# Rescheduling the end of the windowed-attention phase: projection parts, layer-norm statistics, last pairs' matmul order and PE filler work

A Trainium2 kernel in raw Bass, reviewed for correctness before it was run.

## The reference

~~~python
import numpy as np
import jax
import jax.numpy as jnp
def _softmax(x, axis=-1):
    return jax.nn.softmax(x, axis=axis)
def _gelu(x):
    return jax.nn.gelu(x, approximate=True)
def _silu(x):
    return jax.nn.silu(x)
def _sigmoid(x):
    return jax.nn.sigmoid(x)
def _layernorm(x, axis=-1, eps=1e-05):
    m = jnp.mean(x, axis=axis, keepdims=True)
    v = jnp.var(x, axis=axis, keepdims=True)
    return (x - m) / jnp.sqrt(v + eps)
def _scatter_add(tgt, idx, src, axis=0):
    return tgt.at[idx].add(src)
def _segment_sum(src, seg, n):
    return jax.ops.segment_sum(src, seg, n)
kernel_name = 'mk_perceiver_d1_seqx_r4_1a2707'
def setup_inputs(seed: int=0):
    np.random.seed(seed)
    _w = jnp.asarray
    def _rec_inputs():
        import jax
        import jax.numpy as jnp
        _rk = jax.random.key(seed)
        x = -0.0002928 + 1 * jax.random.normal(jax.random.fold_in(_rk, 1), (4, 256, 256), jnp.float32)
        _lenS = 256 - jax.random.randint(jax.random.fold_in(_rk, 7), (4,), 0, max(1, 256 // 4) + 1, jnp.int32)
        _lenS2 = 4096 - jax.random.randint(jax.random.fold_in(_rk, 8), (4,), 0, max(1, 4096 // 4) + 1, jnp.int32)
        _ctx_768P = jax.random.normal(jax.random.fold_in(_rk, 11), (4, 16, 192), jnp.float32)
        _ctx_768c = jax.random.dirichlet(jax.random.fold_in(_rk, 511), 0.3 * jnp.ones((16,), jnp.float32), (4, 4096))
        _ctx_768t = jnp.einsum('bsk,bkd->bsd', _ctx_768c, _ctx_768P)
        _ctx_768t = _ctx_768t * jax.lax.rsqrt(jnp.mean(jnp.square(_ctx_768t)) + 1e-12) * 0.953939
        ctx_768 = 2.09791e-05 + 1.00001 * (_ctx_768t + 0.3 * jax.random.normal(jax.random.fold_in(_rk, 611), (4, 4096, 192), jnp.float32))
        return (x, ctx_768)
    x, ctx_768 = _rec_inputs()
    def _L0_xattn_setup():
        import jax, jax.numpy as jnp
        import numpy as np
        N_HEADS = 16
        EMBED_DIM = 256
        CROSS_DIM = 192
        HEAD_DIM = EMBED_DIM // N_HEADS
        key = jax.random.key(seed)
        ks = jax.random.split(key, 12)
        B, SQ, SKV = (2, 512, 512)
        s_in = 1.0 / np.sqrt(EMBED_DIM)
        s_cross = 1.0 / np.sqrt(CROSS_DIM)
        return {'x': jax.random.normal(ks[0], (B, SQ, EMBED_DIM), jnp.float32), 'y': jax.random.normal(ks[1], (B, SKV, CROSS_DIM), jnp.float32), 'wq': jax.random.normal(ks[2], (EMBED_DIM, EMBED_DIM), jnp.float32) * s_in, 'bq': jax.random.normal(ks[3], (EMBED_DIM,), jnp.float32) * s_in, 'wk': jax.random.normal(ks[4], (EMBED_DIM, CROSS_DIM), jnp.float32) * s_cross, 'bk': jax.random.normal(ks[5], (EMBED_DIM,), jnp.float32) * s_cross, 'wv': jax.random.normal(ks[6], (EMBED_DIM, CROSS_DIM), jnp.float32) * s_cross, 'bv': jax.random.normal(ks[7], (EMBED_DIM,), jnp.float32) * s_cross, 'wo': jax.random.normal(ks[8], (EMBED_DIM, EMBED_DIM), jnp.float32) * s_in, 'bo': jax.random.normal(ks[9], (EMBED_DIM,), jnp.float32) * s_in}
    _L0_xattn_all = _L0_xattn_setup()
    _L0_xattn_in = {k: v for k, v in _L0_xattn_all.items() if k in ('wq', 'bq', 'wk', 'bk', 'wv', 'bv', 'wo', 'bo')}
    del _L0_xattn_all
    def _L0_attn_setup():
        import jax, jax.numpy as jnp
        import numpy as np
        B, L, D = (2, 512, 256)
        H = 16
        HD = D // H
        WINDOW = 64
        def _window_mask(seq_len, window_size, dtype):
            half = window_size // 2
            i = jnp.arange(seq_len)[:, None]
            j = jnp.arange(seq_len)[None, :]
            allowed = jnp.abs(i - j) <= half
            return jnp.where(allowed, jnp.zeros((), dtype), jnp.asarray(-jnp.inf, dtype))
        key = jax.random.key(seed)
        k1, k2, k3 = jax.random.split(key, 3)
        s = 0.02
        return {'x': jax.random.normal(k1, (B, L, D), dtype=jnp.float32), 'w_qkv': jax.random.normal(k2, (D, 3 * D), dtype=jnp.float32) * s, 'b_qkv': jnp.zeros((3 * D,), dtype=jnp.float32), 'w_out': jax.random.normal(k3, (D, D), dtype=jnp.float32) * s, 'b_out': jnp.zeros((D,), dtype=jnp.float32)}
    _L0_attn_all = _L0_attn_setup()
    _L0_attn_in = {k: v for k, v in _L0_attn_all.items() if k in ('w_qkv', 'b_qkv', 'w_out', 'b_out')}
    del _L0_attn_all
    def _L0_ffn_setup():
        import jax, jax.numpy as jnp
        import numpy as np
        D_MODEL = 256
        D_HIDDEN = 1024
        NUM_BANKS = 16
        NUM_SELECTED = 2
        key = jax.random.key(seed)
        ks = jax.random.split(key, 7)
        s = 0.02
        return {'tensor': jax.random.normal(ks[0], (4, 256, D_MODEL), dtype=jnp.float32), 'Wr': jax.random.normal(ks[1], (D_MODEL, NUM_BANKS), dtype=jnp.float32) * s, 'br': jnp.zeros((NUM_BANKS,), dtype=jnp.float32), 'W1': jax.random.normal(ks[2], (NUM_BANKS, D_MODEL, D_HIDDEN), dtype=jnp.float32) * s, 'b1': jnp.zeros((NUM_BANKS, D_HIDDEN), dtype=jnp.float32), 'W2': jax.random.normal(ks[3], (NUM_BANKS, D_HIDDEN, D_MODEL), dtype=jnp.float32) * s, 'b2': jnp.zeros((NUM_BANKS, D_MODEL), dtype=jnp.float32)}
    _L0_ffn_all = _L0_ffn_setup()
    _L0_ffn_in = {k: v for k, v in _L0_ffn_all.items() if k in ('Wr', 'br', 'W1', 'b1', 'W2', 'b2')}
    del _L0_ffn_all
    return {'x': x, 'ctx_768': ctx_768, 'L0_xattn_wq': _L0_xattn_in['wq'], 'L0_xattn_bq': _L0_xattn_in['bq'], 'L0_xattn_wk': _L0_xattn_in['wk'], 'L0_xattn_bk': _L0_xattn_in['bk'], 'L0_xattn_wv': _L0_xattn_in['wv'], 'L0_xattn_bv': _L0_xattn_in['bv'], 'L0_xattn_wo': _L0_xattn_in['wo'], 'L0_xattn_bo': _L0_xattn_in['bo'], 'L0_attn_w_qkv': _L0_attn_in['w_qkv'], 'L0_attn_b_qkv': _L0_attn_in['b_qkv'], 'L0_attn_w_out': _L0_attn_in['w_out'], 'L0_attn_b_out': _L0_attn_in['b_out'], 'L0_ffn_Wr': _L0_ffn_in['Wr'], 'L0_ffn_br': _L0_ffn_in['br'], 'L0_ffn_W1': _L0_ffn_in['W1'], 'L0_ffn_b1': _L0_ffn_in['b1'], 'L0_ffn_W2': _L0_ffn_in['W2'], 'L0_ffn_b2': _L0_ffn_in['b2']}
def reference(x, ctx_768, L0_xattn_wq, L0_xattn_bq, L0_xattn_wk, L0_xattn_bk, L0_xattn_wv, L0_xattn_bv, L0_xattn_wo, L0_xattn_bo, L0_attn_w_qkv, L0_attn_b_qkv, L0_attn_w_out, L0_attn_b_out, L0_ffn_Wr, L0_ffn_br, L0_ffn_W1, L0_ffn_b1, L0_ffn_W2, L0_ffn_b2):
    import jax
    import jax.numpy as jnp
    def _L0_xattn_ref(x, y, wq, bq, wk, bk, wv, bv, wo, bo):
        import jax, jax.numpy as jnp
        import numpy as np
        N_HEADS = 16
        EMBED_DIM = 256
        CROSS_DIM = 192
        HEAD_DIM = EMBED_DIM // N_HEADS
        B, SQ, E = x.shape
        q = x @ wq.T + bq
        k = y @ wk.T + bk
        v = y @ wv.T + bv
        q = q.reshape(B, SQ, N_HEADS, HEAD_DIM).transpose(0, 2, 1, 3)
        k = k.reshape(B, -1, N_HEADS, HEAD_DIM).transpose(0, 2, 1, 3)
        v = v.reshape(B, -1, N_HEADS, HEAD_DIM).transpose(0, 2, 1, 3)
        scale = 1.0 / jnp.sqrt(jnp.asarray(HEAD_DIM, x.dtype))
        score = jnp.einsum('bhqd,bhkd->bhqk', q, k) * scale
        attn = jax.nn.softmax(score, axis=-1)
        out = jnp.einsum('bhqk,bhkd->bhqd', attn, v)
        out = out.transpose(0, 2, 1, 3).reshape(B, SQ, E)
        return out @ wo.T + bo
    def _L0_attn_ref(x, w_qkv, b_qkv, w_out, b_out):
        import jax, jax.numpy as jnp
        import numpy as np
        B, L, D = (2, 512, 256)
        H = 16
        HD = D // H
        WINDOW = 64
        def _window_mask(seq_len, window_size, dtype):
            half = window_size // 2
            i = jnp.arange(seq_len)[:, None]
            j = jnp.arange(seq_len)[None, :]
            allowed = jnp.abs(i - j) <= half
            return jnp.where(allowed, jnp.zeros((), dtype), jnp.asarray(-jnp.inf, dtype))
        b, l, d = x.shape
        qkv = x @ w_qkv + b_qkv
        qkv = qkv.reshape(b, l, 3, H, HD)
        q = jnp.transpose(qkv[:, :, 0], (0, 2, 1, 3))
        k = jnp.transpose(qkv[:, :, 1], (0, 2, 1, 3))
        v = jnp.transpose(qkv[:, :, 2], (0, 2, 1, 3))
        scale = 1.0 / np.sqrt(HD)
        scores = jnp.einsum('bhqd,bhkd->bhqk', q, k) * scale
        scores = scores + _window_mask(l, WINDOW, scores.dtype)[None, None]
        attn = jax.nn.softmax(scores, axis=-1)
        out = jnp.einsum('bhqk,bhkd->bhqd', attn, v)
        out = jnp.transpose(out, (0, 2, 1, 3)).reshape(b, l, d)
        return out @ w_out + b_out
    def _L0_ffn_ref(tensor, Wr, br, W1, b1, W2, b2):
        import jax, jax.numpy as jnp
        import numpy as np
        D_MODEL = 256
        D_HIDDEN = 1024
        NUM_BANKS = 16
        NUM_SELECTED = 2
        logits = jnp.einsum('bsd,de->bse', tensor, Wr) + br
        probs = jax.nn.softmax(logits, axis=-1)
        topv, topi = jax.lax.top_k(probs, NUM_SELECTED)
        gate = jnp.sum(jax.nn.one_hot(topi, NUM_BANKS, dtype=tensor.dtype) * topv[..., None], axis=-2)
        h = jax.nn.relu(jnp.einsum('bsd,edh->bseh', tensor, W1) + b1)
        y = jnp.einsum('bseh,ehm->bsem', h, W2) + b2
        out = jnp.einsum('bse,bsem->bsm', gate, y)
        return out
    x = x + _L0_xattn_ref(_layernorm(x, axis=-1), ctx_768, L0_xattn_wq, L0_xattn_bq, L0_xattn_wk, L0_xattn_bk, L0_xattn_wv, L0_xattn_bv, L0_xattn_wo, L0_xattn_bo)
    x = x + _L0_attn_ref(_layernorm(x, axis=-1), L0_attn_w_qkv, L0_attn_b_qkv, L0_attn_w_out, L0_attn_b_out)
    x = x + _L0_ffn_ref(_layernorm(x, axis=-1), L0_ffn_Wr, L0_ffn_br, L0_ffn_W1, L0_ffn_b1, L0_ffn_W2, L0_ffn_b2)
    return x
_drawn_inputs = setup_inputs
def setup_inputs(seed=0):
    import zlib
    import numpy as np
    out = dict(_drawn_inputs(seed))
    spreads = {'L0_attn_b_qkv': (0.0, 0.292),
     'L0_attn_b_out': (0.0, 0.1),
     'L0_ffn_br': (0.0, 0.525),
     'L0_ffn_b1': (0.0, 0.8),
     'L0_ffn_b2': (0.0, 0.618)}
    factors = {'L0_xattn_bq': 4.875,
     'L0_xattn_bk': 8.0,
     'L0_ffn_Wr': 2.726,
     'L0_ffn_W1': 3.652,
     'L0_ffn_W2': 2.954}
    for name, (base, spread) in spreads.items():
        noise = np.random.default_rng([zlib.crc32(name.encode()), seed]).standard_normal(out[name].shape)
        drawn = base * np.exp(spread * noise) if base else spread * noise
        out[name] = jnp.asarray(drawn.astype(out[name].dtype))
    for name, factor in factors.items():
        out[name] = (out[name] * factor).astype(out[name].dtype)
    return out
~~~

## The kernel before

This version passed the check below.

Parts that the change does not touch are left out, as marked.

~~~python
from contextlib import ExitStack
import numpy as np
import concourse.bass as bass
from concourse import mybir
F32 = mybir.dt.float32
BF16 = mybir.dt.bfloat16
F32R = mybir.dt.float32r
U32 = mybir.dt.uint32
I32 = mybir.dt.int32
ACT = mybir.ActivationFunctionType
ALU = mybir.AluOpType
AX_X = mybir.AxisListType.X
P = 128
BATCH, SEQ, EMB = 4, 256, 256
KV, CTX = 4096, 192
HEADS, HD = 16, 16
TOK = BATCH * SEQ
TT = TOK // P
BT = SEQ // P
KE = EMB // P
CB = CTX // 64
GH = 4
GROUPS = BATCH * HEADS // GH
NG = HEADS // GH
KT = KV // P
CH = 512
NCH = KV // CH
VW = HD + 1
NEG, NP = 2 * HD, 3
STK = 3 * HD + NP
K_AT, Q_AT = (0, HD, NEG + NP), (0, HD, NEG + NP)
K_PART, Q_PART = (0, 0, 1), (0, 1, 0)
QSCALE = 1.0 / HD ** 0.5
EPS = 1e-5
ROOT_BITS = float(0x5F3759DF)
INVERSE_BITS = float(0x7EF311C7)
HALF = 32
WIN = P + HALF
BANKS, HID, NSEL = 16, 1024, 2
HC = HID // P
H = P // 2
FULL, SPLIT = 17, 7
TILES = FULL + SPLIT
LAST = GROUPS - 1
PAIRS = BATCH * NG
RING, XRING, YRING = 6, 5, 3
LATE = 2
PLACES = 2 * TILES
ORDER = [0, 1] + [t for _s in range(SPLIT - 1) for t in (2 * _s + 2, 2 * _s + 3, FULL + _s)] + [FULL - 3, TILES - 1, FULL - 2, FULL - 1]
LOADS = [(2 * _t + _h, _j) for _j, _t in enumerate(ORDER) for _h in range(1 if _t < FULL else 2)]
# ... lines 51 to 56 left out
STEPS = GROUPS * KT
LEAD = 36
FIRST_QUADS = 4
SLOTS, SLOT_OFF = 14, 6
DUOS = GROUPS * NCH // 2
FIRST_DUO = 2 * (FIRST_QUADS - 1)
NW = 4
EARLY_FROM = 4
FIRST_MAX2 = (STEPS - 3, STEPS - 1)
FIRST_V = 4
CLOSE_AT, INVERSE_AT = 2, 14
WIDE = PAIRS - 2
LEAD_JOBS = [("v", 0, 4), ("v", 0, 5), ("turn1", 0), ("turn1", 1), ("v", 0, 6), ("q", 0), ("k", 2), ("v", 0, 7),
             ("q", 1), ("v", 0, 8), ("v", 0, 9), ("k", 3), ("v", 0, 10),
             ("v", 0, 11)]
LEAD_SIZE = {"v": (3, 512), "turn1": (1, 896), "q": (4, 768), "k": (3, 1024)}
PER_STEP = 770
# ... lines 74 to 84 left out
LEAD_PIECES, FIRST_AT = lead_pieces()
FIRST_AT.update((2 * j - 23, [("v", 0, j)]) for j in range(12, KT // 2))
ONES_AT = {-33: 0, -27: 2, -21: 4}
S_BANKS = (0, 2)
T3_BANKS = (4, 5, 0, 1)
BACK_BANK = 1
L3_BANKS = (2, 3)
B2_BANKS = (6, 7, 0, 1)
M_BANKS = (4, 5, 6)
LEAD_BANKS = (4, 6)
W_BANKS = (4, 5, 6)
X_BANK, O_BANK = 6, 7
TOK_BANKS = (X_BANK, 0)
# ... lines 98 to 103 left out
BLOCKS = [(0, 1, _p) for _p in range(NCH // 2)] + [
    (_b, _hp, _p) for _b in range(1, BATCH) for _hp in range(NG // 2) for _p in range(NCH // 2)]
BLOCK_NO = {block: q for q, block in enumerate(BLOCKS)}
def block_step(q):
    return 6 + 8 * q if q < NCH // 2 else 43 + 16 * (q - NCH // 2)
BLOCK_AT = {block_step(_q): _q for _q in range(len(BLOCKS))}
HIGH_AT = {block_step(_q) + 5: _q for _q in range(len(BLOCKS))}
LOW_AT = {block_step(_q) + 7: _q for _q in range(len(BLOCKS))}
CTX_AT = {block_step(BLOCK_NO[_b - 1, 1, _p]) + 9: (_b, _p) for _b in range(1, BATCH) for _p in range(NCH // 2)}
SPLIT_AT = {block_step(BLOCK_NO[_b - 1, 1, _p]) + 24: (_b, _p) for _b in range(1, BATCH) for _p in range(NCH // 2)}
SPLIT_AT.update({-6: (0, 0), 1: (0, 1), 11: (0, 2), 19: (0, 3)})
WK_AT, WV_AT = -7, 33
SPLIT_AT.update({WK_AT: "wk", WV_AT: "wv"})
SPLIT_NO = {SPLIT_AT[n]: i for i, n in enumerate(sorted(SPLIT_AT))}
# ... lines 118 to 134 left out
S_JOBS = [("k", 0)] + [("v", 0, _j) for _j in range(FIRST_V)] + [("k", 1)]
for _n in range(-LEAD, STEPS):
    S_JOBS += ([("s", _n)] if _n >= 0 else []) + side_jobs(_n)
S_NO = {job: n for n, job in enumerate(S_JOBS)}
# ... lines 139 to 142 left out
def weighing():
    plan, waiting = {}, []
    for n in range(STEPS + 2):
        waiting += [n - 2] if n >= 2 else []
        kinds = {job[0] for job in side_jobs(n)} if n < STEPS else set()
        after = {job[0] for job in side_jobs(n + 1)} if n + 1 < STEPS else set()
        put_off = n < STEPS and len(waiting) < 2 and kinds & {"kk", "v"} and not ("neg" in kinds or after & {"kk", "v"})
        if LAST * KT + EARLY_FROM <= n < LAST * KT + EARLY_FROM + 20:
            put_off = n % 2 == 0 and len(waiting) < 2
# ... lines 152 to 154 left out
WEIGHED = weighing()
def v_tiles(j):
    p, i = divmod(j, CH // P)
    return 8 * p + i, 8 * p + CH // P + i
def slot(chunk):
    return (chunk + SLOT_OFF) % SLOTS
OUT2_AT = {10: 0, 13: 1}
LAST_OUT_AT = 4
PARTS = {1: ("turn", 2), 2: ("q", 2), 3: ("k", 2), 4: ("out", 3), 5: ("v", 2), 7: ("turn", 3), 8: ("q", 3), 9: ("k", 3),
         10: ("out", 0), 11: ("v", 3), 13: ("out", 1)}
PART_SIZE = {"turn": 1, "q": KE, "k": KE, "v": BT, "out": 1}
BY_ACT, BY_DVE, IN_HALVES = ("turn", "k", "v"), ("turn", "q", "out"), ("turn", "q", "k", "v")
def parts_done(upto, kinds):
    return sum(PART_SIZE[kind] for i, (kind, _) in PARTS.items() if i <= upto and kind in kinds)
INVERSE2_AT = {5: 0, 9: 1, 10: 2, 11: 3, 13: 4, 15: 5}
STATS2_AT = {12: range(0, 2), 15: range(2, 4)}
CUBE = 0.375 ** 0.5
class Space:
    def __init__(self, nc, at):
        self.nc, self.at = nc, at
    def tile(self, name, shape, dt=F32):
        n = int(np.prod(shape))
# ... lines 177 to 185 left out
def build(nc, a, out, scratch):
    ctx = ExitStack()
    with ctx:
        def semaphore(name):
            return ctx.enter_context(nc.semaphore(name))
        def semaphores(*names):
            return [semaphore(n) for n in names]
        psum = ctx.enter_context(nc.psum_tensor("psum", [P, 8 * CH], F32))
# ... lines 194 to 199 left out
        def neg_bank2(p):
            return bank(W_BANKS[2] if p == PAIRS - 1 else O_BANK)[:, SEQ:2 * SEQ]
        sp_all = Space(nc, (nc.sbuf_base + 31) // 32 * 32)
        x = sp_all.tile("x", (TT, EMB))
        identf = sp_all.tile("identf", (P,))
        identb = sp_all.tile("identb", (P,), BF16)
        stats = sp_all.tile("stats", (TT, 6))
        mv = sp_all.tile("mv", (TT, 2))
        rstd = sp_all.tile("rstd", (TT,))
        var = sp_all.tile("var", (TT,))
        sq = sp_all.tile("sq", (TT,))
        half_var = sp_all.tile("half_var", (TT,))
        o_raw = sp_all.tile("o_raw", (SEQ,))
        o_close = sp_all.tile("o_close", (KE, SEQ))
        total = sp_all.tile("total", (SEQ,))
        inverse = sp_all.tile("inverse", (SEQ,))
        kept = sp_all.at
        s1 = Space(nc, kept)
        keys = s1.tile("keys", (2, SLOTS, CH), F32R)
        after_first = kept + (SLOTS + NCH) * CH * 4
        ctx_lo = Space(nc, s1.at).tile("ctx_lo", (NCH // 2, CB * CH), F32R)
        ctx_in = s1.tile("ctx_in", (NCH // 2, CB * CH))
        key_high = s1.tile("key_high", (2, CH), F32R)
        key_low = s1.tile("key_low", (2, CH), F32R)
        key_f = key_low.bitcast(F32)
        ctx_hi = s1.tile("ctx_hi", (NCH // 2, CB * CH), F32R)
        after_k = s1.at
        vals = s1.tile("vals", (KT, HEADS * VW))
        vals_of = vals.rearrange("p t (h w) -> p t h w", w=VW)
        wts_at = s1.at
        wts = [s1.tile(f"wts{i}", (GH * SEQ,)) for i in range(NW)]
        queries = [s1.tile(f"queries{i}", (2, SEQ), F32R) for i in range(3)]
        first_q = Space(nc, after_k - 2 * KE * TOK * 4)
        query_high = first_q.tile("query_high", (KE, TOK), F32R)
        query_low = first_q.tile("query_low", (KE, TOK), F32R)
        band = Space(nc, s1.at).tile("band", (2, WIN))
        wk = s1.tile("wk", (NG, CB * 64))
        wqkv_hi = Space(nc, s1.at).tile("wqkv_hi", (KE, 3 * EMB), F32R)
        wk_hi = s1.tile("wk_hi", (CB, NG * 64), F32R)
        wk_lo = s1.tile("wk_lo", (CB, NG * 64), F32R)
        banded = Space(nc, s1.at).tile("banded", (8, WIN))
        wv_lo = Space(nc, s1.at).tile("wv_lo", (CB, EMB), F32R)
        wv = s1.tile("wv", (CB, EMB))
        wv_hi = s1.tile("wv_hi", (CB, EMB), F32R)
        wq_at = s1.at
        wq = s1.tile("wq", (KE, EMB))
        error = s1.tile("error", (SEQ,))
        bk = s1.tile("bk", (NG,))
        bk_two = s1.tile("bk_two", (NG // 2,))
        bq = s1.tile("bq", (KE,))
        bo_bc = s1.tile("bo_bc", (EMB,))
        part_max = [s1.tile(f"part_max{i}", (GH * 2, NCH)) for i in range(2)]
        neg_max = s1.tile("neg_max", (GH * 2,))
        neg_rest = s1.tile("neg_rest", (GH * 2,))
        neg_parts = s1.tile("neg_parts", (GH * 2, NP), BF16)
        wo = s1.tile("wo", (KE, EMB))
        bv = s1.tile("bv", (KE,))
        otmp = Space(nc, wq_at).tile("otmp", (BT, EMB))
        xn1 = Space(nc, wts_at - TT * EMB * 4).tile("xn1", (TT, EMB))
        s0 = Space(nc, wts_at)
        xT1 = s0.tile("xT1", (KE, TOK))
        qf = s0.tile("qf", (KE, TOK))
        s3 = Space(nc, kept)
        xn3 = s3.tile("xn3", (TT, EMB))
        wr = s3.tile("wr", (KE, BANKS))
        br = s3.tile("br", (BANKS,))
        b2 = s3.tile("b2", (2 * EMB,))
        bank_no = s3.tile("bank_no", (BANKS,))
        round_up = s3.tile("round_up", (2,))
        place_row = s3.tile("place_row", (1,))
        place_back = s3.tile("place_back", (1,))
        row_no = s3.tile("row_no", (P,))
        tile_no = s3.tile("tile_no", (TILES,))
        pair_no = s3.tile("pair_no", (2 * TT,))
        spare_no = s3.tile("spare_no", (TILES,))
        eighths = s3.tile("eighths", (TT,))
        before_f = s3.tile("before_f", (P,))
        before = s3.tile("before", (P,), BF16)
        ones = s3.tile("ones", (P,), BF16)
        logit = s3.tile("logit", (TT, BANKS))
        less = s3.tile("less", (TT, BANKS))
        less2 = s3.tile("less2", (TT, 2))
        prob2 = s3.tile("prob2", (TT, 2))
        gates = s3.tile("gates", (TT, 2))
        prob = s3.tile("prob", (TT, BANKS))
        psumr = s3.tile("psumr", (TT,))
        prec = s3.tile("prec", (TT,))
        top8 = s3.tile("top8", (TT, 8))
        idx8 = s3.tile("idx8", (TT, 8), U32)
        idxf = s3.tile("idxf", (TT, 2))
        hots = s3.tile("hots", (2, TT, BANKS))
        hot = [hots[:, i] for i in range(2)]
        both = s3.tile("both", (TT, BANKS), BF16)
# ... lines 293 to 295 left out
        x_lo2 = Space(nc, s2.at).tile("x_lo2", (BATCH, KE * SEQ), F32R).rearrange("p b (k t) -> p b k t", k=KE)
        xn2 = s2.tile("xn2", (TT, EMB))
        x_hi2 = s2.tile("x_hi2", (KE, TOK), F32R)
        wqkv_lo = Space(nc, s2.at).tile("wqkv_lo", (KE, 3 * EMB), F32R)
        wqkv = s2.tile("wqkv", (KE, 3 * EMB))
        bqkv = s2.tile("bqkv", (2 * KE,))
        bv2 = s2.tile("bv2", (KE,))
        bo2 = s2.tile("bo2", (EMB,))
        q2 = s2.tile("q2", (2, KE, TOK))
        vals2 = s2.tile("vals2", (TT, HEADS * VW))
        vals2_of = vals2.rearrange("p t (h w) -> p t h w", w=VW)
        wmask = s2.tile("wmask", (4, 2 * WIN))
        wmaskb = s2.tile("wmaskb", (4, 2 * WIN), BF16)
        hmask = s2.tile("hmask", (2,))
        ones2 = s2.tile("ones2", (P,), BF16)
        k2 = s2.tile("k2", (KE, TOK))
        wo2 = s2.tile("wo2", (KE, EMB))
        max_2 = s2.tile("max_2", (2, GH))
        neg_rest2 = s2.tile("neg_rest2", (2, GH))
        neg_parts2 = [s2.tile(f"neg_parts2_{i}", (2, GH, 32), BF16) for i in range(2)]
        assert s2.at <= after_k, (s2.at, after_k)
        s2 = Space(nc, after_k)
        neg_rows2 = [s2.tile(f"neg_rows2_{i}", (SEQ,), BF16) for i in range(2)]
        wT = [s2.tile(f"wT{i}", (GH, WIN)) for i in range(4)]
        o_raw2 = [s2.tile(f"o_raw2_{i}", (SEQ,)) for i in range(3)]
        by_tok = s2.tile("by_tok", (BT, 2, GH * HD))
        tok_inv = [s2.tile(f"tok_inv{i}", (BT * GH,)) for i in range(2)]
        xT3 = [s2.tile(f"xT3_{i}", (KE, SEQ)) for i in range(BATCH)]
        o_close2 = [s2.tile(f"o_close2_{i}", (KE, SEQ)) for i in range(2)]
        total2 = [s2.tile(f"total2_{i}", (SEQ,)) for i in range(2)]
        inverse2 = s2.tile("inverse2", (SEQ,))
        s4 = Space(nc, routed)
        gate = s4.tile("gate", (TT, BANKS))
        gtmp = s4.tile("gtmp", (TT, BANKS))
        gT = s4.tile("gT", (P,))
        filled = s4.tile("filled", (2, BANKS), I32)
        tiles_i = s4.tile("tiles_i", (2, BANKS), I32)
        tiles = s4.tile("tiles", (2, 2 * BANKS))
        ends = [s4.tile(f"ends{i}", (2, 2 * BANKS)) for i in range(2)]
        start = s4.tile("start", (2, BANKS))
        ends_row = s4.tile("ends_row", (BANKS,))
        own_rows = s4.tile("own_rows", (BANKS,))
        start_row = s4.tile("start_row", (BANKS,))
        halves = s4.tile("halves", (BANKS,))
        back = s4.tile("back", (BANKS,))
        twice = s4.tile("twice", (BANKS,))
        leap = s4.tile("leap", (BANKS,))
        half_of = s4.tile("half_of", (BANKS,))
        owns = [s4.tile(f"owns{i}", (BANKS,)) for i in range(3)]
        ownerf = s4.tile("ownerf", (1,))
        slot_of = s4.tile("slot_of", (TT, BANKS))
        past = s4.tile("past", (TT, BANKS))
        slotf = s4.tile("slotf", (2 * TT,))
        owner = s4.tile("owner", (len(LOADS),), I32)
        selected = s4.tile("selected", (2, TT * BANKS))
        slot_i = s4.tile("slot_i", (2 * TT,), I32)
        places = s4.tile("places", (2, 2 * TT), I32)
        placesf = s4.tile("placesf", (2, 2 * TT))
        in_tile = s4.tile("in_tile", (2 * TT, TILES))
        at_tile = s4.tile("at_tile", (2 * TT, TILES + 2 * LATE), F32R)
        gate_hi = s4.tile("gate_hi", (TT, 2), F32R)
        gate_lo = s4.tile("gate_lo", (TT, 2), F32R)
        late_parts = s4.tile("late_parts", (2 * LATE,))
        late_gate = s4.tile("late_gate", (LATE,))
        late_at = s4.tile("late_at", (LATE, TT))
        at_row = s4.tile("at_row", (2 * TT, P), F32R)
        spare = s4.tile("spare", (TILES,))
        second = s4.tile("second", (TILES,))
        from_row = s4.tile("from_row", (TILES,), U32)
        to_row = s4.tile("to_row", (TILES,), U32)
        w1s = [s4.tile(f"w1s{i}", (KE, HID)) for i in range(RING)]
        w2s = [s4.tile(f"w2s{i}", (HC, EMB)) for i in range(RING)]
        b1s = [s4.tile(f"b1s{i}", (HC,)) for i in range(RING)]
        xin = [s4.tile(f"xin{i}", (EMB,)) for i in range(XRING)]
        xTt = [s4.tile(f"xTt{i}", (KE, P)) for i in range(2)]
        hid = [s4.tile(f"hid{i}", (HC, P)) for i in range(2)]
        hid_raw = s4.tile("hid_raw", (HID,))
        yout = [s4.tile(f"yout{i}", (EMB,)) for i in range(YRING)]
        picked = s4.tile("picked", (2 * TT, EMB))
# ... lines 375 to 377 left out
        ld_ctx = [semaphore(f"ld_ctx{c}") for c in range(NCH // 2)]
        ld_k = [semaphore(f"ld_k{i}") for i in range(FIRST_QUADS - 1)]
        ld_duo = [semaphore(f"ld_duo{i}") for i in range(2)]
        st_qk, pool_lo = semaphores("st_qk", "pool_lo")
        ld_o = [semaphore(f"ld_o{i}") for i in range(2)]
        ld_first, pe_first, act_first, dve_firsth, dve_firstl, pool_identb = semaphores(
            "ld_first", "pe_first", "act_first", "dve_firsth", "dve_firstl", "pool_identb")
        ld_q = [semaphore(f"ld_q{i}") for i in range(3)]
# ... lines 386 to 409 left out
        ld_w12 = [semaphore(f"ld_w12{i}") for i in range(RING)]
        ld_x = [semaphore(f"ld_x{i}") for i in range(XRING)]
# ... lines 412 to 417 left out
        st_y = [semaphore(f"st_y{i}") for i in range(YRING)]
        pe_gT, act_gT, pe_b2, dve_b2, dve_out, st_o = semaphores(
            "pe_gT", "act_gT", "pe_b2", "dve_b2", "dve_out", "st_o")
        ld_y = [semaphore(f"ld_y{b}") for b in range(BATCH)]
        st_zero, dve_late, dve_chosen, pe_late = semaphores("st_zero", "dve_late", "dve_chosen", "pe_late")
        pe_lategate = semaphore("pe_lategate")
# ... lines 424 to 457 left out
        def _(e):
# ... lines 459 to 558 left out
            def max_pair(m):
# ... lines 560 to 576 left out
                for i in range(2):
                    if m > LEAD:
                        e.wait_ge(dve_max, maxed(2 * m + i - 3))
                    e.matmul(bank(LEAD_BANKS[m % 2] + i if m < LEAD else M_BANKS[(2 * m + i) % 3]), queries[g % 3][64 * i:64 * i + STK, hh, qt * P:(qt + 1) * P],
                             keys[64 * i:64 * i + STK, hh, slot(g * NCH + c)], start=True, stop=True).then_inc(pe_max, 1)
            def fill(n, job):
                for _ in range(n):
# ... lines 584 to 654 left out
            def masks(dst, r):
                for c in range(4):
                    e.matmul(dst[32 * c:32 * c + 32, 0:2 * WIN], identb[r, r], wmaskb[r, c], start=True, stop=False)
            def max2(p, u):
                b, g, m, par = heads_of(p)
                if p == 0 and u == 0:
# ... lines 661 to 670 left out
                t.then_inc(pe_m2, 1)
            def neg2(p):
                e.wait_ge(dve_neg2, p + 1)
                if p:
# ... lines 675 to 712 left out
            def weigh2(p, kt):
# ... lines 714 to 717 left out
                if p == WIDE - 1 and kt == 0:
                    e.wait_ge(dve_m2, GH * (PAIRS - 1) + 2)
                elif kt == 0:
                    if p:
                        e.wait_ge(act_ocopy2, p)
                    e.wait_ge(x_free, min(p + 2, PAIRS - 1))
                e.wait_ge(act_w2, 2 * p + kt + 1)
                for lo, hi, first in (((0, WIN, True),), ((SEQ - WIN, WIN, False), (WIN, SEQ, True)))[kt]:
# ... lines 726 to 741 left out
            def project2(b):
# ... lines 743 to 747 left out
                i.then_inc(pe_out2, 1)
            def project_third(qt):
                if qt == 0:
                    e.wait_ge(pool_norm2, KE * (BATCH - 1))
                    e.wait_ge(dve_m2, GH * PAIRS)
                    e.wait_ge(act_ocopy2, WIDE)
                for k in range(KE):
# ... lines 755 to 764 left out
            def project_wide():
                e.wait_ge(act_ocopy2, PAIRS + 1)
                for qt in range(BT):
                    e.matmul(bank(L3_BANKS[qt])[:, 0:EMB], o_close2[(BATCH - 1) % 2][:, 0, qt * P:(qt + 1) * P], wo2[:, 0],
                             start=True, stop=False)
            def project_turned():
                e.wait_ge(act_ocopy2, PAIRS + 2)
                for qt in range(BT):
                    e.matmul(bank(L3_BANKS[qt])[:, 0:EMB], o_close2[(BATCH - 1) % 2][:, 1, qt * P:(qt + 1) * P], wo2[:, 1],
                             start=False, stop=True).then_inc(pe_lastout, 1)
            def turn_half(k, dst):
                e.wait_ge(dve_rows2, (BATCH - 1) * BT)
# ... lines 777 to 820 left out
            def part(i):
# ... lines 822 to 826 left out
                if kind == "out":
                    (last_project() if i == LAST_OUT_AT else project2(b))
                elif kind == "turn":
                    turn_batch(b, bank(0)).then_inc(pe_half, 1)
# ... lines 831 to 851 left out
            for n in range(-LEAD, STEPS + 2):
# ... lines 853 to 859 left out
                for job in jobs:
                    if job not in LEAD_JOBS and job[0] in ("kk", "v"):
                        side_job(job)
                if n >= 0:
# ... lines 864 to 871 left out
                if n in FIRST_MAX2:
                    max2(0, FIRST_MAX2.index(n))
            def turn3(b):
                if b < 2:
# ... lines 876 to 882 left out
                        e.wait_ge(dve_rows3, BT)
                for k in range(KE):
                    for j in range(BT):
                        i = e.transpose(bank(T3_BANKS[b])[:, (k * BT + j) * P:(k * BT + j + 1) * P],
                                        xn3[:, b * BT + j, k * P:(k + 1) * P], identf)
                i.then_inc(pe_t3, 1)
            def keep_busy(n, to):
                for _ in range(n):
                    e.matmul(bank(to)[:, 0:P], identb, identb, start=True, stop=True)
            def logits(batches, turned):
                e.wait_ge(act_t3, turned)
                if turned == 2:
                    e.wait_ge(ld_c, 16 * 13)
                    e.wait_ge(dve_turned, 2)
                for b in batches:
# ... lines 898 to 902 left out
                if turned != 3:
                    i.then_inc(pe_lg, 1)
            for i in range(1, PAIRS):
                max2(i, 0)
                if i >= 3:
                    weigh2(i - 3, 0)
                    weigh2(i - 3, 1)
                if i in PARTS:
                    part(i)
                max2(i, 1)
                if i == PAIRS - 1:
                    weigh2(WIDE - 1, 0)
                    weigh2(WIDE - 1, 1)
                neg2(i - 1)
                scores2(i - 1)
            neg2(PAIRS - 1)
            project_third(0)
            project_third(1)
            weigh2(PAIRS - 2, 0)
            weigh2(PAIRS - 2, 1)
            scores2(PAIRS - 1)
            turn_out(PAIRS - 2)
            weigh2(PAIRS - 1, 0)
            weigh2(PAIRS - 1, 1)
            keep_busy(6, L3_BANKS[1])
            turn_out(PAIRS - 1)
            turn_back()
            project_wide()
            project_turned()
            turn3(0)
            turn3(1)
            keep_busy(13, O_BANK)
            logits(range(0, 2), 2)
            keep_busy(15, T3_BANKS[1])
            turn3(3)
            turn3(2)
            keep_busy(6, T3_BANKS[0])
            logits(range(3, 4), 3)
            logits(range(2, 3), 4)
# ... lines 942 to 948 left out
            counts(0)
            keep_busy(28, 5)
            counts(1).then_inc(pe_count, 1)
            e.matmul(bank(3)[:, 0:TT * BANKS], before, both.rearrange("p t e -> p (t e)"), start=True, stop=False)
            for d in range(1, TT):
                i = e.matmul(bank(3)[:, d * BANKS:TT * BANKS], ones, both[:, 0:TT - d].rearrange("p t e -> p (t e)"),
                             start=False, stop=(d == TT - 1))
            i.then_inc(pe_rank, 1)
            keep_busy(40, 5)
            e.wait_ge(pool_gate, 1)
            e.matmul(bank(6)[:, 0:P], gate.rearrange("p t e -> p (t e)"), identf, start=True, stop=True).then_inc(pe_gT, 1)
            e.wait_ge(dve_owns, 1)
            e.matmul(bank(2)[0:1, 0:len(LOADS)], ownerf, identf[:, 0:len(LOADS)], start=True, stop=True).then_inc(pe_owner, 1)
            e.wait_ge(act_gT, 1)
            for i in range(TT // 2):
                rows = slice(i * 2 * BANKS, (i + 1) * 2 * BANKS)
                e.matmul(bank(B2_BANKS[i]), gT[rows], b2[rows], start=True, stop=True).then_inc(pe_b2, 1)
            keep_busy(30, 5)
            for n in range(2 * TT):
                e.wait_ge(pool_attile, n // TT + 1)
# ... lines 969 to 974 left out
            i.then_inc(pe_lategate, 1)
            keep_busy(56, 3)
            def turn(j):
                dst = bank(6 + j % 2)[:, 0:KE * P]
# ... lines 979 to 1062 left out
        def _(e):
# ... lines 1064 to 1077 left out
            def empty(job):
# ... lines 1079 to 1100 left out
                elif kind == "v":
                    b, j = job[1:]
                    t, last = v_tiles(j)
                    if b:
                        e.wait_ge(pe_pv, (b * NG - 1) * KT + last + 1)
                    i = e.activation(
                        vals_of[:, t:last + 1:CH // P, :, 0:HD],
# ... lines 1108 to 1124 left out
            def ocopy(g):
# ... lines 1126 to 1128 left out
                e.activation(o_raw, bank(O_BANK)[:, 0:SEQ], ACT.Copy).then_inc(act_ocopy, 1)
            def ocopy2(p):
                e.wait_ge(pe_v2, 2 * p + 2)
                if 1 < p < PAIRS - 1:
                    e.wait_ge(ld_o[p % 2], closed(GROUPS + p - 2))
                e.activation(o_raw2[2 if p == PAIRS - 1 else p % 2], o_bank2(p), ACT.Copy).then_inc(act_ocopy2, 1)
            e.dma_start(wk[:, 0], a["wkT"][:, 0]).then_inc(ld_wk, 16)
            e.dma_start(bk, a["bk"]).then_inc(ld_wk, 16)
# ... lines 1137 to 1177 left out
            def part(i):
                kind, b = PARTS[i]
                if i == 1:
                    e.wait_ge(pe_early, 10)
                cols = slice(b * SEQ, (b + 1) * SEQ)
                for n in range(PART_SIZE[kind] if kind in BY_ACT else 0):
                    e.wait_ge(pe_half, parts_done(i - 1, IN_HALVES) + n + 1)
                    if kind == "turn":
                        o = e.activation(x_hi2[:, :, cols], bank(0).rearrange("p (k t) -> p k t", k=KE), ACT.Copy)
                    elif kind == "k":
                        o = e.activation(k2[:, n, cols], bank(n)[:, 0:SEQ], ACT.Identity, bias=bqkv[:, KE + n:KE + n + 1])
                    else:
                        o = e.activation(vals2_of[:, b * BT + n, :, 0:HD],
# ... lines 1191 to 1209 left out
            def probs():
                e.wait_ge(dve_sub, 2)
                e.activation(prob, less, ACT.Exp).then_inc(act_prob, 1)
                e.activation(prob2, less2, ACT.Exp).then_inc(act_prob, 1)
            def close_rest():
                p = WIDE - 1
                rows, raw, land = slice(64 * (p % 2), 64 * (p % 2) + 64), o_raw2[p % 2], ld_o[p % 2]
# ... lines 1217 to 1224 left out
            for i in range(1, PAIRS):
                if i >= 3:
                    ocopy2(i - 3)
                if i in PARTS:
                    part(i)
                if i == PAIRS - 1:
                    ocopy2(WIDE - 1)
                    close_rest()
                neg_rows(i - 1)
                exps(i - 1)
            neg_rows(PAIRS - 1)
            ocopy2(PAIRS - 2)
            exps(PAIRS - 1)
            ocopy2(PAIRS - 1)
            bias_wide()
            out_back()
            turned3(0, 1)
            turned3(1, 2)
# ... lines 1243 to 1248 left out
            for j in range(TILES):
# ... lines 1250 to 1259 left out
                for q in range(HC // 2):
                    for half in range(2 if split(j) else 1):
                        cols = slice(half * H, half * H + H) if split(j) else slice(0, P)
                        i = e.activation(hid[j % 2][:, q, cols], src[:, q * P:(q + 1) * P][:, cols], ACT.Relu,
                                         bias=b1s[load_of(j, half) % RING][:, q:q + 1])
                i.then_inc(act_h, 1)
# ... lines 1266 to 1272 left out
        def _(e):
            own = Tally(dve_seq)
            def statistics(tiles):
                sl = slice(tiles[0], tiles[-1] + 1)
                for i in tiles:
# ... lines 1278 to 1284 left out
            def root_first(tiles):
# ... lines 1286 to 1294 left out
                e.scalar_tensor_tensor(c, c, 1.25 / CUBE, c, ALU.add, ALU.mult).then_inc(own.up(), 1)
            def root_rest(tiles, last=None):
                sl = slice(tiles[0], tiles[-1] + 1)
                r, c, h = rstd[:, sl], sq[:, sl], half_var[:, sl]
# ... lines 1299 to 1304 left out
                e.wait_ge(dve_seq, own.n)
                e.scalar_tensor_tensor(r, c, 1.5, r, ALU.add, ALU.mult).then_inc(last if last else own.up(), 1)
            def root(tiles, last=None):
                root_first(tiles)
                root_rest(tiles, last)
# ... lines 1310 to 1341 left out
            def max_end(g):
                e.wait_ge(dve_max, maxed(2 * KT * (g + 1) - 1))
                e.tensor_reduce(neg_max, part_max[g % 2], AX_X, ALU.max, negate=True).then_inc(own.up(), 1)
                if g:
                    e.wait_ge(pe_s, done(("neg", g - 1)))
# ... lines 1347 to 1355 left out
            def guess(u):
# ... lines 1357 to 1362 left out
                else:
                    e.tensor_scalar(inverse.bitcast(I32), total.bitcast(I32), -1.0, INVERSE_BITS, ALU.mult, ALU.add).then_inc(dve_guess, 1)
            def max2(p, u):
                e.wait_ge(pe_m2, 2 * p + u + 1)
                if p:
                    e.wait_ge(dve_m2, GH * p + 2 * u - 2)
                for i in range(2):
                    for qt in range(2):
                        m = e.tensor_tensor_reduce(banded[:, 4 * u + 2 * i + qt], max2_bank(GH * p + 2 * u + i)[:, qt * WIN:(qt + 1) * WIN], band[:, qt],
                                                   1.0, -3.4e38, ALU.add, ALU.max, max_2[:, qt, 2 * u + i:2 * u + i + 1])
                        m.then_inc(*((dve_m2, 1) if qt else (own.up(), 1)))
            def pieces2(p):
                parts = neg_parts2[p % 2]
                if p == 0:
# ... lines 1377 to 1415 left out
            def add_last():
# ... lines 1417 to 1419 left out
                e.tensor_tensor(rows, bank(0, BT).rearrange("p (t c) -> p t c", t=BT)[:, :, 0:EMB], rows, ALU.add).then_inc(dve_half, 1)
                e.wait_ge(dve_half, parts_done(LAST_OUT_AT, BY_DVE))
            def add_last2():
                for qt in range(BT):
# ... lines 1424 to 1426 left out
                    e.tensor_tensor(x[:, i], bank(L3_BANKS[qt])[:, 0:EMB], x[:, i], ALU.add).then_inc(dve_lastx, 1)
            def q_parity(m, cols, src, done):
                for par in range(2):
                    i = e.tensor_scalar(q2[:, par, m, cols], src, bqkv[:, m:m + 1], hmask[:, par:par + 1], ALU.add, ALU.mult)
# ... lines 1431 to 1470 left out
            for n in range(-LEAD, STEPS):
# ... lines 1472 to 1485 left out
                if n == STEPS - LEAD:
                    first = range((BATCH - 1) * BT)
                    e.wait_ge(pool_xadd, BATCH - 1)
                    statistics(first)
                    root(first)
                if n == LAST * KT + 1:
# ... lines 1492 to 1496 left out
                if n in FIRST_MAX2:
                    max2(0, FIRST_MAX2.index(n))
            pieces2(0)
            last = range((BATCH - 1) * BT, TT)
            def over_tiles(v, n=TT):
                return v.rearrange("p (o e) -> p o e", o=1).broadcast_to([P, n, BANKS])
# ... lines 1503 to 1525 left out
                                    ALU.is_equal).then_inc(own.up(), 1)
                e.wait_ge(dve_seq, own.n)
                e.tensor_tensor(both[:, sl], hot[0][:, sl], hot[1][:, sl], ALU.add).then_inc(dve_both, 1)
            lower, upper = range(TT // 2), range(TT // 2, TT)
            for i in range(1, PAIRS):
                max2(i, 0)
                if i not in PARTS:
                    max2(i, 1)
                    pieces2(i)
                if i == LAST_OUT_AT - 1:
                    guess(GROUPS // 2 - 1)
                elif i == LAST_OUT_AT + 1:
                    statistics(last)
                elif i == LAST_OUT_AT + 2:
                    root_rest(last)
                    apply(xn2, last, dve_rows2)
                if i in INVERSE2_AT:
                    inverse_two(INVERSE2_AT[i])
                if i in PARTS and PARTS[i][0] == "turn":
                    b = PARTS[i][1]
                    e.wait_ge(act_half, parts_done(i, BY_ACT))
                    e.tensor_tensor(x_lo2[:, b], bank(0).rearrange("p (k t) -> p k t", k=KE),
                                    x_hi2[:, :, b * SEQ:(b + 1) * SEQ].bitcast(F32), ALU.subtract).then_inc(dve_half, 1)
                if i in PARTS and PARTS[i][0] == "q":
                    b = PARTS[i][1]
                    for m in range(KE):
                        e.wait_ge(pe_half, parts_done(i - 1, IN_HALVES) + m + 1)
                        q_parity(m, slice(b * SEQ, (b + 1) * SEQ), bank(m)[:, 0:SEQ], dve_half)
                if i in OUT2_AT:
                    add_out2(OUT2_AT[i])
                if i == LAST_OUT_AT:
                    add_last()
                if i in STATS2_AT:
                    e.wait_ge(dve_half, parts_done(i, BY_DVE))
                    statistics(STATS2_AT[i])
                if i in PARTS:
                    max2(i, 1)
                    pieces2(i)
                if i == LAST_OUT_AT + 1:
                    root_first(last)
                elif i == PAIRS - 1:
                    root_first(lower)
            inverse_two(WIDE // 2 - 1)
            root_rest(lower, dve_root3)
            tokens(0)
            add_third(0)
            tokens(1)
            add_third(1)
            e.wait_ge(dve_third, BT)
            statistics(upper[:BT])
            add_last2()
            e.wait_ge(dve_lastx, BT)
            statistics(upper[BT:])
            root(upper)
            e.wait_ge(dve_seq, own.n)
# ... lines 1581 to 1770 left out
        def _(e):
# ... lines 1772 to 1808 left out
            def key_ones(chunk, n):
                to = slot(chunk)
                e.memset(keys[:, :, to:to + CH // P].bitcast(F32), 1.0).then_inc(pool_kones, 1)
                e.wait_ge(pool_kones, n)
            def split_queries(m, sl, n):
# ... lines 1814 to 1857 left out
            e.wait_ge(ld_const, 16)
            e.tensor_copy(identb, identf).then_inc(pool_identb, 1)
            e.wait_ge(pool_identb, 1)
            e.wait_ge(act_q, 1)
# ... lines 1862 to 1903 left out
            for n, cols in enumerate((slice(0, 2 * EMB), slice(2 * EMB, 3 * EMB))):
                e.tensor_copy(wqkv_hi[:, :, cols], wqkv[:, :, cols]).then_inc(own.up(), 1)
                e.wait_ge(pool_seq, own.n)
                e.tensor_tensor(wqkv_lo[:, :, cols], wqkv[:, :, cols], wqkv_hi[:, :, cols].bitcast(F32), ALU.subtract).then_inc(pool_w2, 1)
            e.tensor_copy(wmaskb, wmask).then_inc(pool_mask2, 1)
            e.wait_ge(dve_rows2, (BATCH - 1) * BT)
# ... lines 1910 to 1978 left out
        def _(e):
            def scatter_pair(f, c, part, landed):
                to = slot(4 * f + 2 * c)
                for i in range(2):
                    src = (key_high, key_low)[part][64 * c + 32 * i:64 * c + 32 * i + 32]
                    for s in range(3):
                        if K_PART[s] == part:
                            at = 64 * i + K_AT[s]
                            e.dma_start(keys[at:at + HD, :, to:to + 2].bitcast(F32), src.bitcast(F32)).then_inc(landed, 16)
            def scatter_k(f):
                e.wait_ge(act_kones, 4 * f)
# ... lines 1990 to 2137 left out
def layouts(i):
# ... lines 2139 to 2150 left out
    def of_ctx(w):
        return np.ascontiguousarray(np.tile(w.reshape(CB, 64, -1).transpose(1, 0, 2), (2, 1, 1)))
# ... lines 2153 to 2168 left out
    return {
# ... lines 2170 to 2176 left out
        "bk": np.ascontiguousarray(np.tile(by_pair(i["L0_xattn_bk"]).reshape(NG, 64).T, (2, 1))),
# ... lines 2178 to 2193 left out
        "wmask": np.tile(np.where(dist <= HALF, f(0), f(-3e38)).astype(f).reshape(4, 32, 2 * WIN).swapaxes(0, 1), (4, 1, 1)),
# ... lines 2195 to 2207 left out
def kernel(**inputs):
# ... lines 2209 to 2212 left out
    for name, v in layouts({k: np.asarray(v) for k, v in inputs.items()}).items():
        arrays[f"in_{name}"] = v
        aps[name] = nc.dram_tensor(f"in_{name}", v.shape, mybir.dt.from_np(v.dtype), kind="ExternalInput").ap()
    out = nc.dram_tensor("out", (P, TT, EMB), F32, kind="ExternalOutput").ap()
    scratch = {}
    for name, n in (("rows_x", TOK), ("rows_y", 2 * TOK + TILES * P)):
        scratch[name] = nc.dram_tensor(name, (n, EMB), F32, kind="Internal").ap()
    for name, n, width in (("k_high", GROUPS * 64, KV), ("k_low", GROUPS * 64, KV), ("q_high", KE * P, TOK), ("q_low", KE * P, TOK)):
        scratch[name] = nc.dram_tensor(name, (n, width), F32, kind="Internal").ap()
# ... lines 2222 to 2225 left out
~~~

## The change

The change shortens the tail of the second attention. The batch-1 output projection moves one pair later, and the layer-norm statistics are spread over more iterations. Pair 14's weighting runs before the third batch's projection, which is split around the final turns. ScalarE copies pair 14's output before it handles pair 15's maxima, and a short run of filler matmuls keeps TensorE warm while it waits for the exponentials.

~~~diff
--- before.py
+++ after.py
@@ -157,18 +157,18 @@
     p, i = divmod(j, CH // P)
     return 8 * p + i, 8 * p + CH // P + i
 def slot(chunk):
     return (chunk + SLOT_OFF) % SLOTS
-OUT2_AT = {10: 0, 13: 1}
+OUT2_AT = {10: 0, 14: 1}
 LAST_OUT_AT = 4
 PARTS = {1: ("turn", 2), 2: ("q", 2), 3: ("k", 2), 4: ("out", 3), 5: ("v", 2), 7: ("turn", 3), 8: ("q", 3), 9: ("k", 3),
-         10: ("out", 0), 11: ("v", 3), 13: ("out", 1)}
+         10: ("out", 0), 11: ("v", 3), 14: ("out", 1)}
 PART_SIZE = {"turn": 1, "q": KE, "k": KE, "v": BT, "out": 1}
 BY_ACT, BY_DVE, IN_HALVES = ("turn", "k", "v"), ("turn", "q", "out"), ("turn", "q", "k", "v")
 def parts_done(upto, kinds):
     return sum(PART_SIZE[kind] for i, (kind, _) in PARTS.items() if i <= upto and kind in kinds)
-INVERSE2_AT = {5: 0, 9: 1, 10: 2, 11: 3, 13: 4, 15: 5}
-STATS2_AT = {12: range(0, 2), 15: range(2, 4)}
+INVERSE2_AT = {5: 0, 9: 1, 10: 2, 11: 3, 14: 4, 15: 5}
+STATS2_AT = {12: range(0, 1), 13: range(1, 2), 15: range(2, 4)}
 CUBE = 0.375 ** 0.5
 class Space:
     def __init__(self, nc, at):
         self.nc, self.at = nc, at
@@ -885,11 +885,11 @@
                     for j in range(BT):
                         i = e.transpose(bank(T3_BANKS[b])[:, (k * BT + j) * P:(k * BT + j + 1) * P],
                                         xn3[:, b * BT + j, k * P:(k + 1) * P], identf)
                 i.then_inc(pe_t3, 1)
-            def keep_busy(n, to):
+            def keep_busy(n, to, cols=slice(0, P)):
                 for _ in range(n):
-                    e.matmul(bank(to)[:, 0:P], identb, identb, start=True, stop=True)
+                    e.matmul(bank(to)[:, cols], identb, identb, start=True, stop=True)
             def logits(batches, turned):
                 e.wait_ge(act_t3, turned)
                 if turned == 2:
                     e.wait_ge(ld_c, 16 * 13)
@@ -914,19 +914,20 @@
                     weigh2(WIDE - 1, 0)
                     weigh2(WIDE - 1, 1)
                 neg2(i - 1)
                 scores2(i - 1)
-            neg2(PAIRS - 1)
-            project_third(0)
-            project_third(1)
+            keep_busy(12, GH - 1, slice(2 * WIN, 2 * WIN + P))
             weigh2(PAIRS - 2, 0)
             weigh2(PAIRS - 2, 1)
+            neg2(PAIRS - 1)
             scores2(PAIRS - 1)
             turn_out(PAIRS - 2)
+            project_third(0)
             weigh2(PAIRS - 1, 0)
             weigh2(PAIRS - 1, 1)
             keep_busy(6, L3_BANKS[1])
             turn_out(PAIRS - 1)
+            project_third(1)
             turn_back()
             project_wide()
             project_turned()
             turn3(0)
@@ -1228,13 +1229,13 @@
                 if i in PARTS:
                     part(i)
                 if i == PAIRS - 1:
                     ocopy2(WIDE - 1)
-                    close_rest()
                 neg_rows(i - 1)
                 exps(i - 1)
+            close_rest()
+            ocopy2(PAIRS - 2)
             neg_rows(PAIRS - 1)
-            ocopy2(PAIRS - 2)
             exps(PAIRS - 1)
             ocopy2(PAIRS - 1)
             bias_wide()
             out_back()
@@ -1528,17 +1529,17 @@
                 e.tensor_tensor(both[:, sl], hot[0][:, sl], hot[1][:, sl], ALU.add).then_inc(dve_both, 1)
             lower, upper = range(TT // 2), range(TT // 2, TT)
             for i in range(1, PAIRS):
                 max2(i, 0)
-                if i not in PARTS:
+                bare = i not in PARTS and i < PAIRS - 1
+                if bare:
                     max2(i, 1)
                     pieces2(i)
                 if i == LAST_OUT_AT - 1:
                     guess(GROUPS // 2 - 1)
                 elif i == LAST_OUT_AT + 1:
-                    statistics(last)
+                    root_rest(last)
                 elif i == LAST_OUT_AT + 2:
-                    root_rest(last)
                     apply(xn2, last, dve_rows2)
                 if i in INVERSE2_AT:
                     inverse_two(INVERSE2_AT[i])
                 if i in PARTS and PARTS[i][0] == "turn":
@@ -1554,15 +1555,16 @@
                 if i in OUT2_AT:
                     add_out2(OUT2_AT[i])
                 if i == LAST_OUT_AT:
                     add_last()
+                if not bare:
+                    max2(i, 1)
+                    pieces2(i)
                 if i in STATS2_AT:
                     e.wait_ge(dve_half, parts_done(i, BY_DVE))
                     statistics(STATS2_AT[i])
-                if i in PARTS:
-                    max2(i, 1)
-                    pieces2(i)
-                if i == LAST_OUT_AT + 1:
+                if i == LAST_OUT_AT:
+                    statistics(last)
                     root_first(last)
                 elif i == PAIRS - 1:
                     root_first(lower)
             inverse_two(WIDE // 2 - 1)
~~~

## The check

The check is the build for the chip, then a run in the instruction-level simulator with its race detector on. The run must end, and the outputs must be finite and agree with the reference within bounds. The ways it can end:

A. it passes
B. a data race: two accesses to the same memory (SBUF, PSUM or DRAM) that nothing orders, a PSUM bank conflict among them
C. a semaphore race: a wait that different increments can meet, or an increment or clear that is not ordered with a wait and can change what the wait sees
D. deadlock or hang: instructions wait on each other for ever, whether the build finds the cycle, the simulator stops, or the run times out
E. NaN or inf turns up in an output or on the way
F. wrong values: finite, but they differ from the reference by more than the check allows
G. a read of memory that was never written or still holds another tile's data, or an access out of bounds
H. the build refuses the kernel: no space, an operand or instruction that the hardware rules do not allow, or a check of the builder such as low-precision accumulation
I. the chip stops the program with an error

## The review, before the run

**PART table move (13 → 14).** `PARTS`, `OUT2_AT` and `INVERSE2_AT` move together, and the visible `dve_half` and `act_half` thresholds are derived through `parts_done`.
- `parts_done(12, BY_DVE)` is 1+2+1+1+2+1 = 8. It stays 8 at 13 and is 9 at 15.
- `add_out2(0)` at 10 precedes statistics of tiles 0 and 1. `add_out2(1)` at 14 precedes tiles 2 and 3 at 15.
- `project2(1)` at 14 still precedes `weigh2(12, ...)` at 15 in PE order, so `o_close2[1]` is read before batch 3 can refill it.
- `inverse_two(4)` needs pairs 8 and 9. Pair 9 is copied at ACT iteration 12, so nothing is circular.

**DVE order.** `add_last` ends with a wait on `dve_half`, so `statistics(last)` at iteration 4 sees finished rows. `root_first`, `root_rest` and `apply` keep their order, and `own` counts in program order. At 15, `inverse_two(5)` now sits between the two `max2` calls. It needs pairs 10 and 11, copied at ACT iterations 13 and 14, so there is no cycle.

**ACT order.** `ocopy2(PAIRS - 2)` now precedes `neg_rows(PAIRS - 1)`.
- It needs `weigh2(14)`, which PE now issues before `neg2(15)`. That matches, so there is no deadlock.
- Completion of `ocopy2(14)` no longer implies that bank 6's negative rows were read before `turn_out(14)` writes `TOK_BANKS[0]` = 6.
- `scores2(15)` consumes those rows and stands before `turn_out(14)` on PE, so the order should survive.
- `close_rest` moves later. `o_raw2[1]` is not reused, because pair 15 uses `o_raw2[2]`.

**Third projection.** DVE takes `tokens(0)`, `add_third(0)`, `tokens(1)`, `add_third(1)`. PE now emits `turn_out(14)`, `project_third(0)`, `turn_out(15)`, `project_third(1)`, so nothing waits backwards. The output banks are not shown. If both halves shared one bank, `add_third(0)` could now read while `project_third(1)` writes. The earlier order excluded that, because both were written before `turn_out(14)`.

**The new filler (least trusted).** `keep_busy(12, GH - 1, slice(2 * WIN, 2 * WIN + P))` writes bank 3, columns 320:448, on all 128 partitions, with no wait of its own.
- DVE's `max2(15, 1)` reads `max2_bank(...)[:, qt * WIN:(qt + 1) * WIN]`, columns 0:320. The index `GH - 1` and the offset `2 * WIN` indicate that bank 3 is the fourth head's score bank and that its scores may still be live.
- The last visible DVE thresholds before the filler are `dve_m2 >= GH * (PAIRS - 1) + 2` = 62 in `weigh2(13, 0)` and `dve_neg2 >= 15` in `neg2(14)`. The first covers only `max2(15, 0)`, and the second comes from iteration 14.
- The reads of `max2(15, 1)` bring `dve_m2` to 64. That value is first awaited in `project_third(0)`, after the filler.
- DVE now also runs `inverse_two(5)` before those reads, which pushes them towards the filler.

The columns are disjoint, so no value is overwritten. `start=True` clears written bits in a bank with no open group. But the Trainium skill's PSUM page says that a TensorE write and a VectorE read in one bank and quadrant collide even at disjoint columns, and that ordering must be by bank.

The kernel appears to respect this elsewhere. `weigh2` waits on `x_free` with `min(p + 2, PAIRS - 1)`, a count that fits ACT having read the other half of `O_BANK`. The filler has no such guard. A detector working by bank will report it; one working only by bytes will not.

**Other closed points.** The later `keep_busy(6, L3_BANKS[1])` follows the 64 wait in `project_third(0)`. `weigh2(14)` keeps its `act_ocopy2` and `x_free` waits. No new tile, dtype or shape appears. The arithmetic is unchanged, so wrong values or NaN are unlikely.

Chances: A 0.36, B 0.52, C 0.02, D 0.04, E 0.01, F 0.02, G 0.01, H 0.01, I 0.01.

Forecast: B

## The result

The version failed with a data race.

~~~text
PsumBankConflict: PSUM bank conflict (core 0): Activation READ(psum) and the earlier PE WRITE(psum) both use PSUM bank 3, partitions 0-31, and nothing orders them: the earlier instruction is PE instruction #7828 and engine Activation is only synchronized with PE instructions through #7816. Two engines may not access one 2048-byte PSUM bank within the same 32-partition quadrant at the same time, reads included and whether or not their bytes overlap (here partitions 0-127 on PE and 0-127 on Activation): the bank is one single-ported RAM per partition and the hardware does not arbitrate. On trn2 the NEFF runs to completion and NRT reports TRAINIUM_NC_ERROR_TYPE_PSUM_COLLISION (NRT_EXEC_COMPLETED_WITH_ERR, code 1004), a colliding read can return corrupted data and a colliding Activation or DVE write is mostly dropped; measured for every pairing of a PE write, an Activation read or write and a DVE read or write in one block, clean across quadrants and across banks. Order the two with a semaphore wait, or put them on different banks. (neuron-cc's scheduler fences such pairs, in a pass concourse does not run; Tile serializes the accesses to each PSUM bank.)
Prior Instruction I-10861 :  PE Matmult out=[dt.float32@psum_set+1856:[[4096, 128], [1, 128]]] in=[dt.bfloat16@identb_51_set:[[128, 128], [1, 128]], dt.bfloat16@identb_51_set:[[128, 128], [1, 128]]] start_tensor_calc=True stop_tensor_calc=True tile_size=(128, 128) tile_position=(0, 0) 
Current Instruction I-14391 : ACT Activation wait:S[pe_v2]>=25 out=[dt.float32@wT0_155_set:[[640, 128], [1, 640]]] in=[dt.float32@psum_set:[[4096, 128], [512, 4], [1, 160]], 0, 1, 0] func=ActivationFunctionType.Exp  update:S[act_w2]++1
~~~

## The repair

A later version passed the same check. Against the failing version:

~~~diff
--- before.py
+++ after.py
@@ -880,21 +880,21 @@
                         e.wait_ge(act_rows, TT - 1)
                         e.wait_ge(dve_rows3, BT + 1)
                     else:
                         e.wait_ge(dve_rows3, BT)
                 for k in range(KE):
                     for j in range(BT):
                         i = e.transpose(bank(T3_BANKS[b])[:, (k * BT + j) * P:(k * BT + j + 1) * P],
                                         xn3[:, b * BT + j, k * P:(k + 1) * P], identf)
                 i.then_inc(pe_t3, 1)
-            def keep_busy(n, to, cols=slice(0, P)):
+            def keep_busy(n, to):
                 for _ in range(n):
-                    e.matmul(bank(to)[:, cols], identb, identb, start=True, stop=True)
+                    e.matmul(bank(to)[:, 0:P], identb, identb, start=True, stop=True)
             def logits(batches, turned):
                 e.wait_ge(act_t3, turned)
                 if turned == 2:
                     e.wait_ge(ld_c, 16 * 13)
                     e.wait_ge(dve_turned, 2)
                 for b in batches:
                     for j in range(BT):
                         at = (b % 2 * BT + j) * BANKS
                         for k in range(KE):
@@ -909,19 +909,19 @@
                     weigh2(i - 3, 1)
                 if i in PARTS:
                     part(i)
                 max2(i, 1)
                 if i == PAIRS - 1:
                     weigh2(WIDE - 1, 0)
                     weigh2(WIDE - 1, 1)
                 neg2(i - 1)
                 scores2(i - 1)
-            keep_busy(12, GH - 1, slice(2 * WIN, 2 * WIN + P))
+            keep_busy(12, W_BANKS[1])
             weigh2(PAIRS - 2, 0)
             weigh2(PAIRS - 2, 1)
             neg2(PAIRS - 1)
             scores2(PAIRS - 1)
             turn_out(PAIRS - 2)
             project_third(0)
             weigh2(PAIRS - 1, 0)
             weigh2(PAIRS - 1, 1)
             keep_busy(6, L3_BANKS[1])
~~~

## Which parts matter

Each of these was run through the same check:

- only the part of the repair at lines 918 to 918 (from `keep_busy(12, GH - 1, slice(2 * WIN, 2 * WIN + P))`) of the failing version: passed the check

## Why

The fault is one inserted line on TensorE: `keep_busy(12, GH - 1, slice(2 * WIN, 2 * WIN + P))`. `GH` is 4, so the filler writes bank 3. `WIN` is 160, so it writes columns 320 to 447. The tool prints the matmul's output as `psum_set+1856`. Counted in elements, 1856 = 3 × 512 + 320, which is that place.

The other party is a ScalarE Exp whose input is `psum_set:[[4096, 128], [512, 4], [1, 160]]`. That is columns 0 to 159 of banks 0, 1, 2 and 3: which fits one key tile's scores (the `kt` of `weigh2`) for four heads. Its last step reads bank 3.

**Which Exp it is.** The Exp writes `wT0` and waits for `pe_v2` to reach 25. There are four `wT` tiles. `ocopy2(p)` waits for `2 * p + 2`, which fits two increments per pair. If each pair uses two `wT` tiles in turn, `wT0` is free again for pair p after 2(p − 2) + 1 weightings. That equals 25 for p = 14. The body of `exps` is left out, so this is an inference. It agrees with the order of the code.

**Order of events.**
- In the last loop trip, i = 15, TensorE ends with `scores2(i - 1)`, which is pair 14. ScalarE runs `exps(i - 1)` in its own trip 15.
- The filler follows `scores2(14)` directly on TensorE, with no wait inside it.
- The first TensorE wait that proves pair 14's exponentials done is in `weigh2`: `e.wait_ge(act_w2, 2 * p + kt + 1)`. That is 29 for p = 14, kt = 0, and 30 for kt = 1. It stands after the filler.
- So from the end of the scores to that wait, ScalarE may be reading bank 3 while TensorE writes it.

The tool says ScalarE is synchronized through PE instruction #7816, and the filler matmul is #7828. The difference is 12, the filler's length. This fits ScalarE having waited for the last score matmul and for none of the twelve fillers.

The column choice avoids the bytes of the scores (0 to 319), but the bank is shared. The rule is per bank and 32-partition quadrant.

**The repair.** Line 918 becomes `keep_busy(12, W_BANKS[1])`, which is bank 5, columns 0 to 127. That line alone, in the failing version, passed the check. The Exp reads only banks 0 to 3, so the two no longer share a bank. This cures the reported pair and does not merely hide it. Removing the `cols` parameter from `keep_busy` is tidying.

The later version keeps the rest of the rescheduling and passes. The moved parts, the statistics split, the split projection and the ScalarE reordering are therefore not the cause.

**Not settled.** The lines do not show why bank 5 is idle at that point. If `max2_bank` rotates through `W_BANKS` by index modulo 3, index 61 is the last of the maxima in bank 5. TensorE's wait for `dve_m2` 62 before `weigh2(13, 0)` would then cover it. That body is left out, and so is the bank that pair 13's weighting writes, so only the passing run vouches for the bank. Putting the filler behind the wait for `act_w2` 30 would also order it after both of pair 14's exponentials, but would defeat its purpose (not run).

## On a chip

Yes, it can do harm on a chip: if the two overlap in time, the chip raises `PSUM_COLLISION`, the run ends with status 1004, and the Exp can read corrupted scores although the columns are disjoint. This rests on the tool message and on the PSUM page of the Trainium skill, which reports the collision for a TensorE write against a ScalarE read in one bank and quadrant, disjoint columns included. No run on a chip of this kernel is shown, so how often the two overlap is not known.

## The review in hindsight

The forecast was right, and the review named the right line, bank, columns and rule. The deciding step was to refuse disjoint columns as protection: a TensorE write and another engine's read in one bank must be ordered by bank.

It chose the wrong reader. It wrote that "DVE's `max2(15, 1)` reads `max2_bank(...)[:, qt * WIN:(qt + 1) * WIN]`, columns 0:320" and placed that read in bank 3. The body of `max2_bank` is left out, so nothing tied it to bank 3. The tool names a ScalarE Exp.

The visible code pointed there. `scores2(i - 1)` stands directly before the filler, ScalarE calls `exps(i - 1)` in the same trip, and `weigh2` after the filler waits on `act_w2`. The description of the change says the filler keeps TensorE warm "while it waits for the exponentials", which makes the reader of the score banks ScalarE. Following that sentence would have suggested that the filler is meant to run during that read. The review's arithmetic on `dve_m2` 62 and 64 concerned a different pair of accesses, and its doubt whether the detector works by bank was answered by outcome B, which names a PSUM bank conflict.

## What to carry to other kernels

When filler matmuls are added to keep TensorE warm during a wait, ask what TensorE is waiting for and which PSUM banks the other engines may read or write meanwhile; a filler over all partitions must target none of them. Unused columns of a live bank are not free space, because the ordering unit is the bank and quadrant, not the bytes. To check, find the first TensorE wait that proves the reader finished: if it comes later in program order than the filler, and nothing that the reader's engine has waited for (the filler or a later TensorE matmul) proves the filler finished, the two are unordered.
